# A change to a kernel

A Trainium2 kernel in raw Bass. Each change is traced through the code before it is run; then its result is given, and at the end why.

## The inputs

From the reference program:

~~~python
kernel_name = 'mk_sandwich_d1_jaxref_r8_6006b4'
~~~

The reference program's inputs, by name, type and shape:

~~~text
L0_attn_x: float32 [8, 256, 128]
L0_attn_qkv_w: float32 [384, 128]
L0_attn_out_w: float32 [128, 128]
L0_attn_hex_w: float32 [6, 128]
L0_attn_hamming_lambda_logit: float32 []
L0_attn_q6_w: float32 [6, 128]
L0_attn_transforms: float32 [7, 6, 6]
L0_attn_transform_weights: float32 [16, 7]
L0_attn_scale_logit: float32 []
L0_attn_sips_alpha: float32 [1]
L0_attn_sips_beta: float32 [1]
L0_ffn_Wqkv: float32 [6, 128, 3072]
L0_ffn_q_scale: float32 [6, 64]
L0_ffn_k_scale: float32 [6, 64]
L0_ffn_Wo: float32 [6, 1024, 128]
L0_ffn_ln_g: float32 [6, 128]
L0_ffn_ln_b: float32 [6, 128]
L0_ffn_W1: float32 [6, 128, 682]
L0_ffn_b1: float32 [6, 682]
L0_ffn_W2: float32 [6, 341, 128]
L0_ffn_b2: float32 [6, 128]
~~~

## The kernel

This version passes the check below. Parts that the changes do not touch are left out, as marked.

~~~python
from contextlib import ExitStack
import numpy as np
import concourse.bass as bass
from concourse import mybir
F32 = mybir.dt.float32
F32R = mybir.dt.float32r
BF16 = mybir.dt.bfloat16
I32 = mybir.dt.int32
ALU = mybir.AluOpType
ACT = mybir.ActivationFunctionType
AX = mybir.AxisListType
P = 128
B, T, D = 8, 256, 128
NT = B * T // P
TT = T // P
GH = 16
GD = D // GH
GC = GH // 4
NTR, NB = 7, 6
# ... lines 20 to 26 left out
DIN = D * 4 * 2 // 3
# ... lines 28 to 33 left out
UW = 512
UH = UW // HD
UNITS = tuple((i, j) for half in range(2) for j in (half, 2 + half) for i in range(TT))
NUN = len(UNITS)
RING = 4
NV = 2 * TT
NO = 4
# ... lines 41 to 44 left out
EPS = 1e-5
# ... lines 46 to 51 left out
class Steps:
    def __init__(self, eng, s):
        self.eng, self.s, self.before, self.here = eng, s, 0, 0
    def body(self, before):
        self.before, self.here = before, 0
    def then_wait(self, ins, apart=None):
        self.here += 1
        ins.then_inc(self.s, 1)
        if apart is None:
            self.eng.wait_ge(self.s, self.before + self.here)
        else:
            wait_apart(self.eng, apart, self.s, self.before + self.here)
# ... lines 64 to 67 left out
def rsqrt(nc, step, v, t, y, ready=None):
    step.then_wait(nc.vector.tensor_scalar(y.bitcast(I32), v.bitcast(I32), -0.5, float(RSQRT_MAGIC), ALU.mult, ALU.add))
    step.then_wait(nc.vector.tensor_tensor(t, v, y, ALU.mult))
    step.then_wait(nc.vector.tensor_tensor(t, t, y, ALU.mult))
    step.then_wait(nc.vector.tensor_scalar(t, t, -1.0, RSQRT_SCALE, ALU.add, ALU.mult))
    for k, term in enumerate(RSQRT_TERMS):
        step.then_wait(nc.vector.scalar_tensor_tensor(v, v if k else t, term, t, ALU.add, ALU.mult))
    last = nc.vector.scalar_tensor_tensor(y, v, 1.0, y, ALU.add, ALU.mult)
    if ready is None:
        step.then_wait(last)
    else:
        last.then_inc(ready, 1)
def token_norm(nc, dve, step, src, dst, stat, squared, squares_wanted, squares_ready, k):
    s, m, v, t, y = (stat[:, i, :] for i in range(5))
    step.then_wait(nc.vector.tensor_reduce(s, src, AX.X, ALU.add))
    step.then_wait(nc.vector.tensor_scalar(m, s, 1.0 / D, None, ALU.mult))
    nc.vector.tensor_tensor(dst, src, m.unsqueeze(2).to_broadcast([P, NT, D]), ALU.subtract).then_inc(squares_wanted, 1)
    dve.wait_ge(squares_ready, k)
    step.then_wait(nc.vector.tensor_reduce(s, squared, AX.X, ALU.add))
    step.then_wait(nc.vector.tensor_scalar(v, s, 1.0 / D, EPS, ALU.mult, ALU.add))
    rsqrt(nc, step, v, t, y)
    return y.unsqueeze(2).to_broadcast([P, NT, D])
def build_global(nc, x1, X, idf, idb, stage, x, g_qk, g_v, g_bits, g_out, g_tr, g_trw, g_scal, bit_eye, g_low, g_mask,
                 ident, w_qkv, w_loaded, scratch, inverses):
    ctx = ExitStack()
    with ctx:
        def sb(name, shape, dt=F32):
            return ctx.enter_context(nc.sbuf_tensor("g_" + name, shape, dt))
        def sem(name):
            return ctx.enter_context(nc.semaphore("g_" + name))
        xnT = sb("xnT", [P, NT, P])
        xh = sb("xh", [P, 2, 2 * T], F32R)
        xl = sb("xl", [P, 2, 2 * T], F32R)
        y = sb("y", [P, NT, D])
        stat = sb("stat", [P, 5, NT])
# ... lines 103 to 106 left out
        wv = sb("wv", [P, D])
        wout = sb("wout", [P, D])
# ... lines 109 to 114 left out
        val = sb("val", [P, 2, 2 * TT, GH, 32])
# ... lines 116 to 118 left out
        nmx = sb("nmx", [P, NQ, 4, TT])
# ... lines 120 to 132 left out
        rawb = ctx.enter_context(nc.psum_tensor("g_rawb", [P, 2, 512], F32))
# ... lines 134 to 137 left out
        x_loaded, id_loaded, w_in = sem("x_loaded"), sem("id_loaded"), sem("weights_loaded")
        dev_ready, squared, normed, step_s = sem("dev_ready"), sem("squared"), sem("normed"), sem("vector_step")
        xt_ready, xt_copied, cleared, w_split = sem("xT_ready"), sem("xT_copied"), sem("cleared"), sem("weights_split")
        half_tanh, tw_shifted, tw_exp, tw_ready = sem("half_tanh"), sem("tw_shifted"), sem("tw_exp"), sem("tw_ready")
        twT_ready, twT_copied, mixed, mix_ready, scal_ready = sem("twT_ready"), sem("twT_copied"), sem("mixed"), sem("mix_ready"), sem("scal_ready")
        mix_full, mix_high, pool_step = sem("mix_full"), sem("mix_high"), sem("pool_step")
        xs_ready, aux_ready, aux_high, aux_free = sem("xs_ready"), sem("aux_ready"), sem("aux_high"), sem("aux_free")
        bits_tanh, bits_high, bits_ready = sem("bits_tanh"), sem("bits_high"), sem("bits_ready")
        raw_ready, raw_tanh, scaled, add_ready, scored, exped = (
            sem("raw_ready"), sem("raw_tanh"), sem("scaled"), sem("addend_ready"), sem("scored"), sem("exped"))
        pT_ready, pT_copied, o_ready, o_copied = sem("pT_ready"), sem("pT_copied"), sem("o_ready"), sem("o_copied")
        o_stored, o_back, on_ready = sem("o_stored"), sem("o_back"), sem("on_ready")
        sums_back, sums_inverse, r_stored = sem("sums_back"), sem("sums_inverse"), sem("inverses_stored")
        LOADS, OUT_LAG = 11, 10
        thf, prf, pTf = (t[:].rearrange("p s h k -> p (s h k)") for t in (th, pr, pT))
        xin, squares = (f[:, 0:NT * D].rearrange("p (n d) -> p n d", d=D) for f in (thf, prf))
# ... lines 154 to 157 left out
        four = (rawb[:, 0, :], rawb[:, 1, :], addb[:, 0, :], addb[:, 1, :])
# ... lines 159 to 165 left out
        for p in range(NP):
            rest = projections(p + 1) if p + 1 < NP else []
            for Q in range(8 * p, 8 * p + 8):
                for at in "CAB":
                    if at == "C" and Q % 4 == 2 and Q >= OUT_LAG:
                        step_here = ("out", (Q - OUT_LAG) // 4, 0)
                    elif rest and (Q, at) != (8 * p, "B"):
# ... lines 173 to 175 left out
                    place[Q, at] = len(order)
# ... lines 177 to 189 left out
        def _(sp):
            sp.dma_start(x1[:], x.rearrange("(n p) d -> p n d", p=P)).then_inc(x_loaded, 16)
            sp.dma_start(idf[:], ident).then_inc(id_loaded, 16)
# ... lines 193 to 216 left out
        def _(pool):
            step = Steps(pool, pool_step)
            nc.gpsimd.memset(X[:, :, 0:1], 0.0)
            nc.gpsimd.memset(yf[0:KB, 0:2 * GC * P], 0.0).then_inc(cleared, 1)
            step.then_wait(nc.gpsimd.memset(val[:], 0.0))
# ... lines 222 to 224 left out
            nc.gpsimd.tensor_copy(idb[:], idf[:])
            nc.gpsimd.tensor_copy(wbits_h[:], wbits_in)
            step.then_wait(nc.gpsimd.tensor_copy(wqk_h[:], wqk_in))
            nc.gpsimd.tensor_tensor(wbits_l[:], wbits_in, wbits_h[:].bitcast(F32), ALU.subtract)
            nc.gpsimd.tensor_tensor(wqk_l[:], wqk_in, wqk_h[:].bitcast(F32), ALU.subtract).then_inc(w_split, 1)
            def split_x(p):
# ... lines 231 to 234 left out
                step.then_wait(nc.gpsimd.tensor_copy(xh[:, p % 2, :], src))
# ... lines 236 to 239 left out
            def normalize(b):
# ... lines 241 to 243 left out
                nc.gpsimd.tensor_tensor(on[:], oc[:], oden[:], ALU.mult).then_inc(on_ready, 1)
# ... lines 245 to 258 left out
        def _(act):
            def square(k):
                act.wait_ge(dev_ready, k)
                nc.scalar.activation(squares, xin, ACT.Square).then_inc(squared, 1)
            def aux_step(at):
                if at not in place:
                    return
                project(place[at])
# ... lines 267 to 276 left out
            def tanh(Q, t):
                act.wait_ge(raw_ready, 2 * Q + t + 1)
                nc.scalar.activation(th[:, Q % 2, :, columns(t)], rawb[:].rearrange(by_head, i=2)[:, :, 0:P + P * t], ACT.Tanh,
# ... lines 280 to 296 left out
            nc.scalar.activation(tw[:, 16:16 + NTR], tw[:, 8:8 + NTR], ACT.Exp, scale=1.0 / TEMP,
                                 accum_out=tw[:, 24:25]).then_inc(tw_exp, 1)
            for i in range(NT // 4):
                act.wait_ge(xt_ready, i + 1)
# ... lines 301 to 320 left out
            for i in range(NT // 4):
                act.wait_ge(xt_ready, NT // 4 + i + 1)
                nc.scalar.activation(X[:, 2 * i:2 * i + 2, 1:1 + T], four[i].rearrange("p (b t) -> p b t", b=2), ACT.Copy).then_inc(xt_copied, 1)
        @block.vector
        def _(dve):
            step = Steps(dve, step_s)
            dve.wait_ge(x_loaded, 16)
            r = token_norm(nc, dve, step, x1[:], xin, stat, squares, dev_ready, squared, 1)
            nc.vector.tensor_tensor(xin, xin, r, ALU.mult).then_inc(normed, 1)
            dve.wait_ge(w_in, 16 * (LOADS - 1))
            step.then_wait(nc.vector.tensor_reduce(tw[:, 25:26], tw[:, 0:NTR], AX.X, ALU.max))
            nc.vector.tensor_scalar(tw[:, 8:8 + NTR], tw[:, 0:NTR], tw[:, 25:26], None, ALU.subtract).then_inc(tw_shifted, 1)
            dve.wait_ge(half_tanh, 1)
            nc.vector.tensor_scalar(scal[:, 4:5], scal[:, 4:5], -0.25, -0.25, ALU.mult, ALU.add)
            nc.vector.tensor_scalar(scal[:, 5:6], scal[:, 5:6], -1.0 / NB, -1.0 / NB, ALU.mult, ALU.add)
            nc.vector.tensor_scalar(scal[:, 7:8], scal[:, 2:3], -1.0, None, ALU.mult)
            nc.vector.reciprocal(scal[:, 6:7], scal[:, 3:4]).then_inc(scal_ready, 1)
            dve.wait_ge(tw_exp, 1)
            step.then_wait(nc.vector.reciprocal(tw[:, 26:27], tw[:, 24:25]))
            nc.vector.tensor_scalar(tw[:, 32:32 + NTR], tw[:, 16:16 + NTR], tw[:, 26:27], None, ALU.mult).then_inc(tw_ready, 1)
# ... lines 341 to 345 left out
            for copy in range(3):
                at = 2 * NB * copy + NB
                last = nc.vector.tensor_scalar(mix_in.rearrange("p (h e) -> p h e", h=GH)[:, :, at:at + NB],
                                               ob[0:KB, 0:NB * GH].rearrange("p (e h) -> p h e", e=NB),
                                               scal[0:KB, 5:6], None, ALU.mult)
            step.then_wait(last)
            for e in range(2 * GC):
                last = nc.vector.scalar_tensor_tensor(mix_in[:, P * e:P * e + P], eye[:], scal[0:KB, 4:5],
                                                      mix_in[:, P * e:P * e + P], ALU.mult, ALU.add)
# ... lines 355 to 357 left out
            nc.vector.scalar_tensor_tensor(mix[:], mix_hi.bitcast(F32), low_rows[0:KB, 2:3], mix_in, ALU.mult, ALU.add).then_inc(mix_ready, 1)
            def aux_step(at):
                if at not in place:
                    return
                project(place[at])
            def project(k):
                kind, p, c = order[k]
                if kind == "bits":
# ... lines 366 to 368 left out
                    last = nc.vector.scalar_tensor_tensor(bits_s[:, p % 2, :], high[:, k % 3, :].bitcast(F32), low_rows[:, 3:4], bits[:],
                                                          ALU.mult, ALU.add)
# ... lines 371 to 373 left out
                elif kind == "val":
# ... lines 375 to 378 left out
                    nc.vector.tensor_copy(val[:, p % 2, :, :, 0:GD], aux_bank(k).rearrange("p (t h d) -> p t h d", t=2 * TT, h=GH)).then_inc(aux_free, 1)
                elif kind == "out":
                    dve.wait_ge(aux_ready, k + 1)
                    nc.vector.tensor_copy(y[:, TT * p:TT * p + TT, :], aux[:, 0:T].rearrange("p (t d) -> p t d", t=TT)).then_inc(aux_free, 1)
                else:
# ... lines 384 to 387 left out
                    nc.vector.scalar_tensor_tensor(dst[:, p % 2, c, :], high[:, k % 3, :].bitcast(F32), low_rows[:, low:low + 1], aux_bank(k),
                                                   ALU.mult, ALU.add).then_inc(aux_free, 1)
            def factor(Q, t):
                dve.wait_ge(raw_tanh, 2 * Q + t + 1)
                if t:
                    beside = th[:, Q % 2, :, P:2 * P]
                    nc.vector.tensor_scalar(beside, beside, scal[:, 7:8], None, ALU.mult)
                diagonal = th[:, Q % 2, :, 2 * P * t:2 * P * t + P]
                nc.vector.scalar_tensor_tensor(diagonal, diagonal, scal[:, 7:8], mask[:].unsqueeze(1).to_broadcast([P, 4, P]),
                                               ALU.mult, ALU.add).then_inc(scaled, 1)
            def score(Q, t):
                dve.wait_ge(scaled, 2 * Q + t + 1)
                dve.wait_ge(add_ready, 2 * Q + t + 1)
                for h in range(4):
                    s = th[:, Q % 2, h, columns(t)]
                    nc.vector.tensor_tensor_reduce(s, s, addb[:, h // 2, T * (h % 2):T * (h % 2) + P + P * t], 1.0, 3e38, ALU.add, ALU.min,
# ... lines 404 to 433 left out
            r = token_norm(nc, dve, step, y[:], xin, stat, squares, dev_ready, squared, 2)
            step.then_wait(nc.vector.tensor_tensor(xin, xin, r, ALU.mult))
            step.then_wait(nc.vector.tensor_tensor(x1[:], x1[:], xin, ALU.add))
            r = token_norm(nc, dve, step, x1[:], xin, stat, squares, dev_ready, squared, 3)
            nc.vector.tensor_tensor(xin, xin, r, ALU.mult).then_inc(normed, 1)
        @block.tensor
        def _(pe):
            mm = nc.tensor.matmul
            def to_features():
                for i in range(NT // 4):
                    for q in range(4):
                        last = nc.tensor.transpose(four[i][:, P * q:P * q + P], xin[:, 4 * i + q, :], idf[:])
                    last.then_inc(xt_ready, 1)
            def aux_step(at):
                if at not in place:
                    return
                k = place[at]
                pe.wait_ge(aux_free, k)
                project(k)
            def project(k):
                kind, p, c = order[k]
                bank, s = aux_bank(k), p % 2
                if kind == "bits" or kind == "qk":
                    pe.wait_ge(xs_ready, p + 1)
                    w_hi, w_lo = (wbits_h[:], wbits_l[:]) if kind == "bits" else (wqk_h[:, c, :], wqk_l[:, c, :])
                    mm(bank, w_hi, xh[:, s, :], start=True, stop=False)
                    mm(bank, w_hi, xl[:, s, :], start=False, stop=False)
                    last = mm(bank, w_lo, xh[:, s, :], start=False, stop=True)
                elif kind == "left":
                    pe.wait_ge(bits_ready, p + 1)
                    last = mm(bank, mix[:, P * c:P * c + P], bits_s[0:KB, s, :], start=True, stop=True)
                elif kind == "val":
                    for t in range(2 * TT):
                        last = mm(bank[:, D * t:D * t + D], xnT[:, 4 * p + t, :], wv[:], start=True, stop=True)
                else:
                    pe.wait_ge(on_ready, p + 1)
                    for t in range(TT):
                        last = mm(bank[:, D * t:D * t + D], on[:, P * t:P * t + P], wout[:], start=True, stop=True)
                last.then_inc(aux_ready, 1)
            def raw(Q, t):
                U, p, s, q, at = 2 * Q + t, Q // 8, Q // 8 % 2, Q % 4, T * (Q // 4 % 2)
# ... lines 475 to 478 left out
                for h in (0, 2, 1, 3):
                    c, r0 = 2 * (q // 2) + h % 2, 64 * (q % 2) + 32 * (h // 2)
                    rows = slice(r0, r0 + 32)
                    last = mm(rawb[:, h // 2, T * (h % 2):T * (h % 2) + T], qk[rows, s, c, at + P * t:at + P * t + P], qk[rows, s, GC + c, at:at + T],
                              start=True, stop=True, tile_position=(r0, 0))
                last.then_inc(raw_ready, 1)
            def addend(Q, t):
                U, s, c, at = 2 * Q + t, Q // 8 % 2, Q % 4, T * (Q // 4 % 2)
                if U:
                    pe.wait_ge(scored, 4 * U)
                for i in range(2):
                    for k in range(2):
                        rows = slice(64 * k, 64 * k + 64)
                        last = mm(addb[:, k, T * i:T * i + T], left[rows, s, 2 * c + i, at + P * t:at + P * t + P], bits_s[rows, s, at:at + T],
                                  start=True, stop=True, tile_position=(64 * k, 0))
                last.then_inc(add_ready, 1)
            def transpose_probs(Q, i):
# ... lines 496 to 498 left out
                for h in range(2):
                    for t in range(3):
                        last = nc.tensor.transpose(ptb[:, h, P * t:P * t + P], pr[:, Q % 2, 2 * i + h, P * t:P * t + P], idf[:])
                last.then_inc(pT_ready, 1)
            def weigh_values(Q):
# ... lines 504 to 506 left out
                s, t0 = Q // 8 % 2, TT * (Q // 4 % 2)
                for h in range(4):
                    mm(ob[32 * h:32 * h + 32, 0:T], val[:, s, t0, 4 * (Q % 4) + h, :], pT[:, Q % 2, h, 0:T], start=True, stop=False,
                       tile_position=(0, 32 * h))
                for h in range(4):
                    last = mm(ob[32 * h:32 * h + 32, P:T], val[:, s, t0 + 1, 4 * (Q % 4) + h, :], pT[:, Q % 2, h, T:GS], start=False, stop=True,
# ... lines 513 to 518 left out
            nc.tensor.transpose(ob[0:NTR, 0:GH], tw[:, 32:32 + NTR], idf[0:GH, 0:GH]).then_inc(twT_ready, 1)
            pe.wait_ge(w_in, 16 * (LOADS - 1))
            pe.wait_ge(twT_copied, 1)
            for e in range(NB):
                last = mm(ob[0:KB, GH * e:GH * e + GH], tr[:, e, :], twT[:], start=True, stop=True)
# ... lines 524 to 532 left out
            pe.wait_ge(xt_copied, NT // 4)
# ... lines 534 to 554 left out
def build_layers(nc, x1, X, idf, idb, stage, w_loaded, w_qkv, qk_scale, w_o, ffn_par, w_1, w_2, rot, w_mask, out):
    ctx = ExitStack()
    with ctx:
        def sb(name, shape, dt=F32):
            return ctx.enter_context(nc.sbuf_tensor(name, shape, dt))
        def sem(name):
            return ctx.enter_context(nc.semaphore(name))
        wh = sb("wh", [P, 3 * INNER], F32R)
        wl = sb("wl", [P, 3 * INNER], F32R)
        wo = sb("wo", [P, QC, D])
        w1 = sb("w1", [P, 2 * FC, P])
        w2 = sb("w2", [P, FC, D])
        fpar = sb("fpar", [P, 3 + 2 * FC])
        qks = sb("qks", [P, DEPTH, 2, HD])
        rotb = sb("rotb", [P, 2, TT, 2, HD])
        rots = sb("rots", [P, 2, TT, 2, HD])
# ... lines 571 to 574 left out
        part = sb("part", [P, NUN, UW])
        nrm = sb("nrm", [P, 3, NUN * UH + TT])
# ... lines 577 to 583 left out
        rden = sb("rden", [P, TT, GN])
        O = sb("O", [P, TT, H, HD])
# ... lines 586 to 589 left out
        dg = sb("dg", [P, TT, P])
        t1 = sb("t1", [P, T])
        xn = sb("xn", [P, T])
        center1 = sb("center1", [P, P])
# ... lines 594 to 596 left out
        stat = sb("stat", [P, 5, NT])
        rawb = ctx.enter_context(nc.psum_tensor("rawb", [P, 2, 512], F32))
        wide = ctx.enter_context(nc.psum_tensor("wide", [P, 2, 512], F32))
        scb = ctx.enter_context(nc.psum_tensor("scb", [P, 2, 512], F32))
        tb = ctx.enter_context(nc.psum_tensor("tb", [P, 2, 512], F32))
        const_in, wo_in, ffn_in = sem("constants_loaded"), sem("wo_loaded"), sem("ffn_weights_loaded")
        cleared, wmask_ready, center_set = sem("cleared"), sem("wmask_ready"), sem("center_set")
        v_step, p_step = sem("vector_step"), sem("pool_step")
        w_high, w_low, rot_ready = sem("w_high"), sem("w_low"), sem("rot_ready")
        xs_ready, raw_ready, squared, turned, added, norm_done = (
            sem("xs_ready"), sem("raw_ready"), sem("squared"), sem("turned"), sem("added"), sem("norm_done"))
        root_ready, scaled, tq_ready, tq_copied = sem("root_ready"), sem("qk_scaled"), sem("qkT_ready"), sem("qkT_copied")
        residual = sem("residual_added")
        v_ready, v_copied, v_moved = sem("v_ready"), sem("v_copied"), sem("v_moved")
        s_ready, centered, exped, pt_ready, pt_copied, o_ready, o_read = (
            sem("scores_ready"), sem("centered"), sem("exped"), sem("pT_ready"), sem("pT_copied"), sem("o_ready"), sem("o_read"))
        ot_ready, ot_copied, y_ready, xf_ready = sem("oT_ready"), sem("oT_copied"), sem("y_ready"), sem("xf_ready")
        mean_ready, dev_ready, dsq_ready, var_ready, dg_ready, rs_ready, xn_ready = (
# ... lines 615 to 632 stand in the diff
        def need_apart(eng, s, count):
            if not isinstance(count, int) or count > 0:
                wait_apart(eng, cleared, s, count)
        def probs_at(g, h):
            return h ^ g % 2
        def layers_begun(n):
            return (n + B - 1) // B
        def layer_of(n):
            return n // B
        def walk_layers(eng, step):
            step(0, 0, True, False, False, False, first=0)
            step(1, 1, True, True, False, False)
            step(2, 2, True, True, True, False)
            with eng.Fori(3, B - 1) as b:
                step(b, b, True, True, True, True)
            step(B - 1, B - 1, True, True, True, True, following=1)
            with eng.Fori(1, DEPTH - 1) as l:
                step(l * B, 0, True, True, True, True, first=l)
                with eng.Fori(1, B - 1) as b:
                    step(l * B + b, b, True, True, True, True)
                step(l * B + B - 1, B - 1, True, True, True, True, following=l + 1)
            step(LAST - B, 0, True, True, True, True, first=DEPTH - 1)
            with eng.Fori(1, B) as b:
# ... lines 656 to 662 stand in the diff
            step(1, 1, True, True, False, False)
            step(2, 2, True, True, True, False)
            with eng.Fori(3, B) as b:
                step(b, b, True, True, True, True)
            with eng.Fori(1, DEPTH) as l:
                top(l)
                with eng.Fori(0, B) as b:
# ... lines 670 to 676 stand in the diff
            sp.sem_inc(x_updated, B)
            sp.sem_inc(hid_ready, UP)
            for dst, src in ((rotb[:], rot), (qks[:], qk_scale), (mask_in, w_mask)):
                sp.dma_start(dst, src).then_inc(const_in, 16)
            def load_ffn(l):
                for dst, src in ((w1[:], w_1), (w2[:], w_2), (fpar[:], ffn_par)):
                    sp.dma_start(dst, src[l]).then_inc(ffn_in, 16)
            def layer(l, more):
                move_values(l * B)
                if more:
                    sp.wait_ge(w_low, sp.to_reg(WPARTS * (l + 1)))
# ... lines 688 to 691 left out
                sp.wait_ge(x_updated, sp.to_reg(B + l * B))
# ... lines 693 to 712 left out
        def _(pool):
            step_p = Steps(pool, p_step)
            nc.gpsimd.memset(ones[:], 1.0)
            nc.gpsimd.memset(center1[:], -1.0 / D).then_inc(center_set, 1)
            pool.wait_ge(center_set, 1)
            nc.gpsimd.tensor_tensor(center1[:], center1[:], idf[:], ALU.add)
# ... lines 719 to 729 left out
            def prepare(n, b):
                step_p.body(n * BODY)
                wait_apart(pool, cleared, x_updated, n + 1)
                need_apart(pool, v_ready, n * NV)
                need_apart(pool, added, n * NUN)
                nc.gpsimd.tensor_copy(xh[0:64, WIN:WIN + T], X[0:64, b, 1:1 + T])
                step_p.then_wait(nc.gpsimd.tensor_copy(xh[64:P, WIN:WIN + T], X[64:P, b, 0:T]), cleared)
                nc.gpsimd.tensor_tensor(xl[0:64, WIN:WIN + T], X[0:64, b, 1:1 + T], xh[0:64, WIN:WIN + T].bitcast(F32), ALU.subtract)
                nc.gpsimd.tensor_tensor(xl[64:P, WIN:WIN + T], X[64:P, b, 0:T], xh[64:P, WIN:WIN + T].bitcast(F32),
                                        ALU.subtract).then_inc(xs_ready, 1)
                assert step_p.here == BODY
            def split_low(l, k):
                at = slice(UW * PARTS[k], UW * PARTS[k] + UW)
                pool.wait_ge(w_high, l * WPARTS + k + 1)
                nc.gpsimd.tensor_tensor(wl[:, at], stage[:, at], wh[:, at].bitcast(F32), ALU.subtract).then_inc(w_low, 1)
            def add_turned(n, u):
                pool.wait_ge(turned, n * NUN + u + 1)
                if u == 0:
                    pool.wait_ge(xs_ready, n + 1)
                need(pool, tq_ready, (n - 1) * NUN + u + 1)
                dst = part[:, u, :].rearrange("p (h s e) -> p h s e", s=2, e=HD // 2)
                c, s = (cs[:, u % RING, k, :].rearrange("p (h s e) -> p h s e", s=2, e=HD // 2) for k in range(2))
                nc.gpsimd.tensor_tensor(dst[:, :, 0, :], c[:, :, 0, :], s[:, :, 1, :], ALU.add)
                nc.gpsimd.tensor_tensor(dst[:, :, 1, :], c[:, :, 1, :], s[:, :, 0, :], ALU.add).then_inc(added, 1)
            def apply_norms(a, u, F):
                pool.wait_ge(root_ready, a + 1)
                pool.wait_ge(added, a * NUN + u + 1)
# ... lines 757 to 759 left out
                nc.gpsimd.tensor_tensor(p3, p3, nrm[:, 2, UH * u:UH * u + UH].unsqueeze(2).to_broadcast([P, UH, HD]),
                                        ALU.mult).then_inc(scaled, 1)
            def top(l):
                pass
            def step(n, b, F, A, C, E, first=None, following=None):
                later = first is not None and not (isinstance(first, int) and first == 0)
                if F:
                    prepare(n, b)
                if isinstance(first, int) and first == 0:
                    pool.wait_ge(xs_ready, 1)
                    for k in range(WPARTS):
                        split_low(0, k)
                if A:
                    apply_norms(n-1, 0, F)
                    apply_norms(n-1, 1, F)
                    apply_norms(n-1, 2, F)
                    apply_norms(n-1, 3, F)
                if F:
                    add_turned(n, 0)
                    add_turned(n, 1)
                if A:
                    apply_norms(n-1, 4, F)
                    apply_norms(n-1, 5, F)
                    apply_norms(n-1, 6, F)
                if F:
                    add_turned(n, 2)
                if A:
                    apply_norms(n-1, 7, F)
                if F:
                    add_turned(n, 3)
                    add_turned(n, 4)
                if later:
                    for k in range(3, WPARTS):
                        split_low(first, k)
                if following is not None:
                    for k in range(3):
                        split_low(following, k)
                if F:
                    add_turned(n, 5)
                    add_turned(n, 6)
                    add_turned(n, 7)
            walk_layers(pool, step)
        @block.scalar
        def _(act):
            def top(l):
                pass
            def square(n, u):
                act.wait_ge(raw_ready, n * NUN + u + 1)
                if u % 2 == 0:
                    need(act, norm_done, n * (NUN // 2) + u // 2 - 1)
                nc.scalar.activation(sq[:, u % RING, :], rawb[:, u % 2, :], ACT.Square).then_inc(squared, 1)
            def copy_qk(a, u):
                i, j = UNITS[u]
                act.wait_ge(tq_ready, a * NUN + u + 1)
# ... lines 814 to 817 left out
                nc.scalar.activation(dst, wide[:, u % 2, :].rearrange("p (c t) -> p c t", c=4), ACT.Copy).then_inc(tq_copied, 1)
            def copy_values(n, j):
# ... lines 820 to 822 left out
                half, i = j // TT, j % TT
# ... lines 824 to 832 left out
            def copy_oT(t, k):
                if k == 0:
                    need(act, y_ready, t)
                act.wait_ge(ot_ready, t * NO + k + 1)
                i, c = k % 2, 4 * (k // 2)
                if i == 0:
                    dst, src = OT[:, c:c + 4, 0:P], wide[:, 0, :].rearrange("p (c q) -> p c q", c=4)
                else:
                    dst = OT[:, c:c + 4, P:T].rearrange("p c (a q) -> p c a q", a=2)
                    src = wide[:, 1, :].rearrange("p (c a q) -> p c a q", c=4, a=2)[:, :, ::-1, :]
                nc.scalar.activation(dst, src, ACT.Copy).then_inc(ot_copied, 1)
            def diagonals(r, n):
                act.wait_ge(root_ready, n)
                for i in range(TT):
                    last = nc.scalar.activation(dg[:, i, :], idf[:], ACT.Copy, scale=nrm[:, 2, NORMS + i:NORMS + i + 1])
                last.then_inc(dg_ready, 1)
            def split_high(l, k):
                if k == 0:
                    act.wait_ge(w_loaded, 16 * (l + 1))
                if not isinstance(l, int) or l > 0:
                    if k < 4:
                        act.wait_ge(raw_ready, l * B * NUN - NUN + 2 * k + 2)
                    else:
                        act.wait_ge(v_ready, l * B * NV - NV + 2 * (k - 4) + 2)
                at = slice(UW * PARTS[k], UW * PARTS[k] + UW)
                nc.scalar.activation(wh[:, at], stage[:, at], ACT.Copy).then_inc(w_high, 1)
            def align(t, bt):
                act.wait_ge(residual, t + 1)
                need(act, mean_ready, t)
                nc.scalar.activation(xf[0:64, :], X[0:64, bt, 1:1 + T], ACT.Copy)
                nc.scalar.activation(xf[64:P, :], X[64:P, bt, 0:T], ACT.Copy).then_inc(xf_ready, 1)
# ... lines 864 to 867 left out
            def square_dev(t):
                act.wait_ge(dev_ready, t + 1)
                need(act, var_ready, t)
                nc.scalar.activation(dsq[:], dev[:], ACT.Square, scale=D ** -0.5).then_inc(dsq_ready, 1)
# ... lines 872 to 877 left out
            def step(n, b, F, A, C, E, first=None, following=None):
# ... lines 879 to 943 left out
                        split_high(following, k)
                if A:
                    probs(a, 2)
                    copy_pT(a, 2)
                if F:
                    square(n, 6)
                if A:
                    probs(a, 3)
                    copy_pT(a, 3)
                if F:
                    copy_values(n, 0)
# ... lines 955 to 965 stand in the diff
            A_BODY = 2 * NG
            E_BODY = 1
            a_step = sem("vector_attention_step")
            e_step = sem("vector_ffn_step")
            step_a, step_e = Steps(dve, a_step), Steps(dve, e_step)
            def scale_rotation(l, k):
                if k == 0:
                    dve.wait_ge(const_in, 16 * CONSTS)
                nc.vector.tensor_tensor(
                    rots[:, k, :, :, :].rearrange("p i c d -> p (i c) d"), rotb[:, k, :, :, :].rearrange("p i c d -> p (i c) d"),
                    qks[:, bass.ds(l, 1), k, :].to_broadcast([P, 2 * TT, HD]), ALU.mult).then_inc(rot_ready, 1)
# ... lines 977 to 979 left out
            def rotate(n, u):
                i, j = UNITS[u]
                dve.wait_ge(squared, n * NUN + u + 1)
                need(dve, added, n * NUN + u + 1 - RING)
                dst = cs[:, u % RING, :, :].rearrange("p k (h d) -> p k h d", d=HD)
                src = rawb[:, u % 2, :].rearrange("p (h d) -> p h d", d=HD).unsqueeze(1).to_broadcast([P, 2, UH, HD])
                tab = rots[:, j // 2, i, :, :].unsqueeze(2).to_broadcast([P, 2, UH, HD])
                nc.vector.tensor_tensor(dst, src, tab, ALU.mult).then_inc(turned, 1)
            def sum_squares(n, u):
                dve.wait_ge(squared, n * NUN + u + 2)
                nc.vector.tensor_reduce(nrm[:, 0, UH * u:UH * u + 2 * UH],
                                        sq[:, u % RING:u % RING + 2, :].rearrange("p k (h d) -> p (k h) d", d=HD), AX.X, ALU.add).then_inc(norm_done, 1)
            def roots(n, t, F, C):
                lo, hi = 0 if F else NORMS, NORMS + TT if C else NORMS
                v, s, y = (nrm[:, i, lo:hi] for i in range(3))
                if F:
                    dve.wait_ge(norm_done, (n + 1) * (NUN // 2))
                    need(dve, scaled, n * NUN)
                    last = nc.vector.tensor_scalar(nrm[:, 0, 0:NORMS], nrm[:, 0, 0:NORMS], NORM_FLOOR, None, ALU.max)
                if C:
                    dve.wait_ge(var_ready, t + 1)
                    last = nc.vector.tensor_scalar(nrm[:, 0, NORMS:NORMS + TT], tb[:, 0, 0:TT], EPS, None, ALU.add)
                step_v.then_wait(last)
                rsqrt(nc, step_v, v, s, y, root_ready)
                wait_apart(dve, cleared, root_ready, n + 1)
            def center(a, g):
# ... lines 1006 to 1008 left out
                step_a.then_wait(nc.vector.tensor_reduce(mx[:, g % 2, :], s3, AX.X, ALU.max))
                nc.vector.tensor_tensor(pr[:, g % 2, :].rearrange("p (u k) -> p u k", u=NB32), s3,
                                        mx[:, g % 2, :].unsqueeze(2).to_broadcast([P, NB32, KW]), ALU.subtract).then_inc(centered, 1)
            def take_o(a, g):
                dve.wait_ge(o_ready, a * NG + g + 1)
                if g == 0:
                    need(dve, ot_ready, a * NO)
                ov = wide[:, :, 0:GN * VW].rearrange("p i (h v) -> p i h v", h=GN)
                step_a.then_wait(nc.vector.reciprocal(rden[:].unsqueeze(3), ov[:, :, :, HD:VW]))
                nc.vector.tensor_tensor(O[:, :, GN * g:GN * g + GN, :], ov[:, :, :, 0:HD],
                                        rden[:].unsqueeze(3).to_broadcast([P, TT, GN, HD]), ALU.mult).then_inc(o_read, 1)
            def add_attention(t, bt):
                dve.wait_ge(y_ready, t + 1)
                nc.vector.tensor_tensor(X[:, bt, 1:1 + T], X[:, bt, 1:1 + T], tb[:, 1, 0:T], ALU.add).then_inc(residual, 1)
            def norm_x(r):
# ... lines 1024 to 1026 left out
                step_e.then_wait(nc.vector.tensor_tensor(t1[:], dev[:], tb[:, 0, 0:T], ALU.mult))
                nc.vector.tensor_scalar(xn[:], t1[:], fpar[:, 0:1], fpar[:, 1:2], ALU.mult, ALU.add).then_inc(xn_ready, 1)
            def gate(r, j):
                dve.wait_ge(gelu_ready, r * FC + j + 1)
                nc.vector.scalar_tensor_tensor(hid[:, j, :], tb[:, j % 2, T:2 * T], fpar[:, 3 + j:4 + j], gl[:, j % 2, :],
                                               ALU.add, ALU.mult).then_inc(hid_ready, 1)
            def add_ffn(r, br):
                dve.wait_ge(y2_ready, r + 1)
                nc.vector.scalar_tensor_tensor(X[:, br, 1:1 + T], tb[:, 0, 0:T], fpar[:, 2:3], X[:, br, 1:1 + T],
                                               ALU.add, ALU.add).then_inc(x_updated, 1)
            def step(n, b, F, A, C, E, first=None):
                a, t, r = n - 1, n - 2, n - 3
                bt, br = (b + B - 2) % B, (b + B - 3) % B
                step_v.body(n * V_BODY)
# ... lines 1041 to 1092 left out
                assert step_a.here == (A_BODY if A else 0) and step_v.here == (V_BODY if F or C else 0)
                assert step_e.here == (E_BODY if E else 0)
            dve.wait_ge(cleared, 1)
            step(0, 0, True, False, False, False, first=0)
            step(1, 1, True, True, False, False)
            step(2, 2, True, True, True, False)
            with dve.Fori(3, B) as b:
                step(b, b, True, True, True, True)
            with dve.Fori(1, DEPTH) as l:
                step(l * B, 0, True, True, True, True, first=l)
                with dve.Fori(1, B) as b:
                    step(l * B + b, b, True, True, True, True)
            step(LAST, 0, False, True, True, True)
# ... lines 1106 to 1117 stand in the diff
            def top(l):
                pass
            def raw(n, l, u):
                i, j = UNITS[u]
                if u == 0:
                    pe.wait_ge(xs_ready, n + 1)
                if u % 2 == 0:
                    pe.wait_ge(w_low, WPARTS * l + 1 + u // 2)
                need(pe, squared, n * NUN + u - 1)
                need(pe, turned, n * NUN + u - 1)
                ps, cols = rawb[:, u % 2, :], slice(UW * j, UW * j + UW)
                x_hi, x_lo = xh[:, WIN + P * i:WIN + P * i + P], xl[:, WIN + P * i:WIN + P * i + P]
                mm(ps, x_hi, wh[:, cols], start=True, stop=False)
                mm(ps, x_hi, wl[:, cols], start=False, stop=False)
                mm(ps, x_lo, wh[:, cols], start=False, stop=True).then_inc(raw_ready, 1)
            def values(n, l, j):
                half, i = j // TT, j % TT
# ... lines 1135 to 1142 left out
                mm(ps, x_hi, wh[:, cols], start=True, stop=False)
                mm(ps, x_hi, wl[:, cols], start=False, stop=False)
                mm(ps, x_lo, wh[:, cols], start=False, stop=True).then_inc(v_ready, 1)
            def transpose_qk(a, u, C):
                pe.wait_ge(scaled, a * NUN + u + 1)
                if u < 2:
                    if C:
                        pe.wait_ge(ot_copied, (a - 1) * NO + 3 + u)
                else:
                    pe.wait_ge(tq_copied, a * NUN + u - 1)
                for c in range(4):
                    last = nc.tensor.transpose(wide[:, u % 2, P * c:P * c + P], part[:, u, P * c:P * c + P], idf[:])
# ... lines 1155 to 1157 left out
            def scores(a, pair):
                wait_apart(pe, cleared, tq_copied, a * NUN + (NUN // 2 if pair == 0 else NUN))
# ... lines 1160 to 1164 left out
                for g in groups:
                    for h in range(GN):
                        r0, m0 = score_tile(g, h)
                        mm(scb[m0:m0 + WIN, g % 2, :], idb[r0:r0 + HD, r0:r0 + WIN], wmask[r0:r0 + HD, :], start=True, stop=False,
                           tile_position=(r0, m0))
                for at, u in enumerate(BLOCKS):
                    for g in groups:
                        for h in range(GN):
                            c, (r0, m0) = 2 * g + h // 2, score_tile(g, h)
                            last = mm(scb[m0:m0 + WIN, g % 2, KW * at:KW * at + KW], qT[r0:r0 + HD, c, WIN * u:WIN * u + WIN],
                                      kT[r0:r0 + HD, c, WIN * u:WIN * u + KW], start=False, stop=at == NB32 - 1, tile_position=(r0, m0))
                        if at == NB32 - 1:
                            last.then_inc(s_ready, 1)
            def transpose_probs(a, g):
                pe.wait_ge(exped, a * NG + g + 1)
                for u in range(NU):
                    last = nc.tensor.transpose(scb[:, g % 2, P * u:P * u + P], pr[:, g % 2, P * u:P * u + P], idf[:])
                last.then_inc(pt_ready, 1)
            def weigh_values(a, g):
                wait_apart(pe, cleared, pt_copied, a * NG + g + 1)
                if g == 0:
                    pe.wait_ge(tq_copied, (a + 1) * NUN)
# ... lines 1187 to 1189 left out
                for h in range(GN):
                    p0 = WIN * probs_at(g, h)
                    for at, u in enumerate(BLOCKS):
                        k0, q0 = KW * (at % 2), WIN * (u % 4 ^ 2 * (u // 4))
                        last = mm(wide[q0:q0 + WIN, u // 4, VW * h:VW * h + VW], pT[k0:k0 + KW, g % 2, at // 2, p0:p0 + WIN],
                                  V[k0:k0 + KW, at // 2, GN * g + h, :], start=True, stop=True, tile_position=(k0, q0))
                last.then_inc(o_ready, 1)
            def transpose_o(t, k):
                if k == 0:
                    pe.wait_ge(o_read, (t + 1) * NG)
                elif k >= 2:
                    pe.wait_ge(ot_copied, t * NO + k - 1)
                i, c0 = k % 2, 4 * (k // 2)
                for c in range(c0, c0 + 4):
                    last = nc.tensor.transpose(wide[:, k % 2, P * (c - c0):P * (c - c0) + P],
                                               O[:, i, 2 * c:2 * c + 2, :].rearrange("p h d -> p (h d)"), idf[:])
                last.then_inc(ot_ready, 1)
            def project_out(t, half):
# ... lines 1208 to 1210 left out
                pe.wait_ge(ot_copied, t * NO + 2 * half + 2)
                for c in range(4 * half, 4 * half + 4):
                    last = mm(tb[:, 1, 0:T], wo[:, c, :], OT[:, c, :], start=c == 0, stop=c == QC - 1)
                if half == 1:
                    last.then_inc(y_ready, 1)
            def means(t, E):
# ... lines 1217 to 1219 left out
                mm(tb[:, 1, 0:T], center1[:], xf[:], start=True, stop=True).then_inc(mean_ready, 1)
            def variances(t, E):
                if E:
                    pe.wait_ge(x_updated, B + t)
                pe.wait_ge(dsq_ready, t + 1)
                for i in range(TT):
                    last = mm(tb[:, 0, i:i + 1], dsq[:, P * i:P * i + P], ones[:, 0:1], start=True, stop=True)
                last.then_inc(var_ready, 1)
            def spread_root(r):
                pe.wait_ge(dg_ready, r + 1)
                for i in range(TT):
                    last = mm(tb[:, 0, P * i:P * i + P], ones[:], dg[:, i, :], start=True, stop=True)
                last.then_inc(rs_ready, 1)
            def hidden(r, j, C):
                if j == 0:
                    pe.wait_ge(ffn_in, 16 * FFN_PARTS * layers_begun(r + 1))
                    pe.wait_ge(xn_ready, r + 1)
                if j == 1:
                    if C:
                        pe.wait_ge(residual, r + 2)
                elif j == 2:
                    pe.wait_ge(hid_ready, UP + r * FC + 1)
                mm(tb[:, j % 2, 0:T], w1[:, FC + j, :], xn[:], start=True, stop=True)
                mm(tb[:, j % 2, T:2 * T], w1[:, j, :], xn[:], start=True, stop=True).then_inc(h_ready, 1)
            def ffn_out(r):
                pe.wait_ge(hid_ready, UP + (r + 1) * FC)
                for j in range(FC):
                    last = mm(tb[:, 0, 0:T], w2[:, j, :], hid[:, j, :], start=j == 0, stop=j == FC - 1)
                last.then_inc(y2_ready, 1)
            def step(n, b, F, A, C, E):
# ... lines 1250 to 1265 left out
                if E:
                    spread_root(r)
# ... lines 1268 to 1272 left out
                if E:
                    hidden(r, 0, C)
                if A:
                    transpose_qk(a, 2, C)
                if E:
                    hidden(r, 1, C)
# ... lines 1279 to 1284 left out
                if E:
                    hidden(r, 2, C)
# ... lines 1287 to 1303 left out
                if E:
                    ffn_out(r)
# ... lines 1306 to 1314 left out
                    transpose_probs(a, 2)
                if F:
                    raw(n, l, 7)
                if A:
                    weigh_values(a, 2)
                    transpose_probs(a, 3)
                if F:
                    values(n, l, 0)
                if A:
                    weigh_values(a, 3)
                if F:
# ... lines 1326 to 1338 stand in the diff
            return ctx.enter_context(nc.sbuf_tensor(name, shape, dt))
        x1 = sb("x1", [P, NT, D])
        X = sb("X", [P, B, 1 + T])
        idf = sb("idf", [P, P])
        idb = sb("idb", [P, P], BF16)
        stage = sb("stage", [P, 3 * INNER])
        w_loaded = ctx.enter_context(nc.semaphore("w_loaded"))
        scratch = nc.dram_tensor("scratch", (P, GC * T), F32, kind="Internal").ap()
        inverses = nc.dram_tensor("inverses", (4, GC * T), F32, kind="Internal").ap()
        build_global(nc, x1, X, idf, idb, stage, a["x"], a["g_qk"], a["g_v"], a["g_bits"], a["g_out"], a["g_tr"], a["g_trw"],
                     a["g_scal"], a["bit_eye"], a["g_low"], a["g_mask"], a["ident"], a["w_qkv"], w_loaded, scratch, inverses)
        build_layers(nc, x1, X, idf, idb, stage, w_loaded, a["w_qkv"], a["qk_scale"], a["w_o"], a["ffn_par"], a["w_1"], a["w_2"],
                     a["rot"], a["w_mask"], out)
def constants():
# ... lines 1353 to 1374 left out
    def by_token(first, second):
        return np.concatenate([first, second], 0).T.reshape(TT, P, HD)
# ... lines 1377 to 1380 left out
def lay_out(i):
    f = np.float32
    i = {k: np.asarray(v) for k, v in i.items()}
    a = dict(x=i["L0_attn_x"].reshape(B * T, D))
    wt = i["L0_attn_qkv_w"].T
    g_qk = np.zeros((P, 2 * GC, 4, 32), f)
    heads = wt[:, 0:2 * D].reshape(P, 2, 2, 2, 2, 2, GD).transpose(0, 1, 2, 5, 3, 4, 6).reshape(P, 2 * GC, 4, GD)
# ... lines 1388 to 1390 left out
    a["g_v"] = wt[:, 2 * D:]
    g_bits = np.zeros((P, 2, 64), f)
    for at in range(0, KB, 2 * NB):
        g_bits[:, :, at:at + NB] = i["L0_attn_hex_w"].T[:, None, :]
        g_bits[:, :, at + NB:at + 2 * NB] = i["L0_attn_q6_w"].T[:, None, :]
# ... lines 1396 to 1407 left out
    a["w_o"] = i["L0_ffn_Wo"].reshape(DEPTH, QC, P, D).transpose(0, 2, 1, 3)
    w_1 = np.zeros((DEPTH, D, 2, FC * P), f)
    w_1[:, :, :, 0:DIN] = i["L0_ffn_W1"].reshape(DEPTH, D, 2, DIN)
    a["w_1"] = w_1.reshape(DEPTH, D, 2 * FC, P)
    w_2 = np.zeros((DEPTH, FC * P, D), f)
    w_2[:, 0:DIN] = i["L0_ffn_W2"]
    a["w_2"] = w_2.reshape(DEPTH, FC, P, D).transpose(0, 2, 1, 3)
# ... lines 1415 to 1421 left out
def kernel(**inputs):
# ... lines 1423 to 1427 left out
    out = nc.dram_tensor("out_dram", (B * T, D), F32, kind="ExternalOutput").ap()
    build(nc, aps, out)
    r = run_bass_kernel_spmd(nc, [{k + "_dram": v for k, v in arrays.items()}], core_ids=[0])
    return r.results[0]["out_dram"].reshape(B, T, D)
~~~

## The check

Each version is built for the chip and then run in the instruction-level simulator with its race detector on. The run must end, and the outputs must be finite and agree with the reference within bounds. A version can fail by a data race, a semaphore race, a deadlock, NaN or inf, wrong values, a read of memory that it has not written, or a refusal by the build. The simulator fills memory that was never written with NaN and refuses most reads of bytes that still belong to an earlier tile.

## Change 1, to the kernel above

~~~diff
--- before.py
+++ after.py
@@ -615,18 +615,18 @@
             sem("mean_ready"), sem("dev_ready"), sem("dsq_ready"), sem("var_ready"), sem("diagonal_ready"), sem("rstd_ready"), sem("xn_ready"))
         h_ready, gelu_ready, hid_ready, y2_ready, x_updated = (
             sem("hidden_ready"), sem("gelu_ready"), sem("gated"), sem("ffn_ready"), sem("x_updated"))
-        xt_ready, fdev_ready, fsquared, finished, stored = (
-            sem("xT_ready"), sem("final_dev_ready"), sem("final_squared"), sem("finished"), sem("stored"))
+        xt_ready, fsquared, finished, stored = sem("xT_ready"), sem("final_squared"), sem("finished"), sem("stored")
         LAST = DEPTH * B
+        EARLY = 6 * TT
         NORMS = NUN * UH
         V_BODY = 1 + RSQRT_STEPS - 1
         CONSTS, FFN_PARTS, WPARTS, VMOVES = 3, 3, 6, 3
         PARTS = (0, 2, 1, 3, 4, 5)
         partf = part[:].rearrange("p a t -> p (a t)")
         mask_in = partf[:, NUN * UW - NB32 * KW:NUN * UW]
-        fdev = partf[:, 0:NT * D].rearrange("p (n d) -> p n d", d=D)
-        fy = partf[:, NT * D:2 * NT * D].rearrange("p (n d) -> p n d", d=D)
         fsq = stage[:, 0:NT * D].rearrange("p (n d) -> p n d", d=D)
+        def centered_tile(k):
+            return (rawb, wide)[k // 8][:, k // 4 % 2, P * (k % 4):P * (k % 4) + P]
         def need(eng, s, count):
             if not isinstance(count, int) or count > 0:
                 eng.wait_ge(s, count)
@@ -656,7 +656,6 @@
                 step(LAST - B + b, b, True, True, True, True)
             step(LAST, 0, False, True, True, True)
             step(LAST + 1, 1, False, False, True, True)
-            step(LAST + 2, 2, False, False, False, True)
         def walk(eng, top, step):
             top(0)
             step(0, 0, True, False, False, False)
@@ -670,7 +669,6 @@
                     step(l * B + b, b, True, True, True, True)
             step(LAST, 0, False, True, True, True)
             step(LAST + 1, 1, False, False, True, True)
-            step(LAST + 2, 2, False, False, False, True)
         block = ctx.enter_context(nc.Block())
         @block.sync
         def _(sp):
@@ -955,11 +953,16 @@
                     square(n, 7)
                     copy_values(n, 1)
             walk_layers(act, step)
-            act.wait_ge(fdev_ready, 1)
-            nc.scalar.activation(fsq, fdev, ACT.Square).then_inc(fsquared, 1)
+            step(LAST + 2, 2, False, False, False, True)
+            for k in range(NT):
+                act.wait_ge(xt_ready, k // TT + 1)
+                nc.scalar.activation(fsq[:, k, :], centered_tile(k), ACT.Square, accum_out=stat[:, 0, k:k + 1]).then_inc(fsquared, 1)
+            tokens = out.rearrange("(n p) d -> p n d", p=P)
             act.wait_ge(finished, 1)
-            act.dma_start(out.rearrange("(n p) d -> p n d", p=P), x1[:]).then_inc(stored, 16)
-            act.wait_ge(stored, 16)
+            act.dma_start(tokens[:, 0:EARLY, :], x1[:, 0:EARLY, :]).then_inc(stored, 16)
+            act.wait_ge(finished, 2)
+            act.dma_start(tokens[:, EARLY:NT, :], x1[:, EARLY:NT, :]).then_inc(stored, 16)
+            act.wait_ge(stored, 32)
         @block.vector
         def _(dve):
             step_v = Steps(dve, v_step)
@@ -1106,12 +1109,14 @@
             step(LAST + 1, 1, False, False, True, True)
             step(LAST + 2, 2, False, False, False, True)
             step_v.body((LAST + 2) * V_BODY)
-            for i in range(NT // 4):
-                dve.wait_ge(xt_ready, i + 1)
-                step_v.then_wait(nc.vector.tensor_copy(fy[:, 4 * i:4 * i + 4, :], (rawb, wide)[i // 2][:, i % 2, :].rearrange("p (n d) -> p n d", n=4)))
-            f = token_norm(nc, dve, step_v, fy, fdev, stat, fsq, fdev_ready, fsquared, 1)
-            step_v.then_wait(nc.vector.tensor_tensor(fdev, fdev, f, ALU.mult))
-            nc.vector.tensor_tensor(x1[:], x1[:], fdev, ALU.add).then_inc(finished, 1)
+            for lo, hi in ((0, EARLY), (EARLY, NT)):
+                total, v, t, y = (stat[:, q, lo:hi] for q in (0, 2, 3, 4))
+                dve.wait_ge(fsquared, hi)
+                step_v.then_wait(nc.vector.tensor_scalar(v, total, 1.0 / D, EPS, ALU.mult, ALU.add))
+                rsqrt(nc, step_v, v, t, y)
+                for k in range(lo, hi):
+                    last = nc.vector.scalar_tensor_tensor(x1[:, k, :], centered_tile(k), stat[:, 4, k:k + 1], x1[:, k, :], ALU.mult, ALU.add)
+                last.then_inc(finished, 1)
         @block.tensor
         def _(pe):
             mm = nc.tensor.matmul
@@ -1326,13 +1331,25 @@
                     values(n, l, 1)
             pe.wait_ge(wmask_ready, 1)
             walk(pe, top, step)
-            pe.wait_ge(x_updated, B + LAST)
-            for i in range(NT // 4):
-                for q in range(4):
-                    k = 4 * i + q
-                    last = nc.tensor.transpose((rawb, wide)[i // 2][:, i % 2, P * q:P * q + P],
-                                               X[:, k // TT, 1 + P * (k % TT):1 + P * (k % TT) + P], idf[:])
+            def center_tokens(b):
+                pe.wait_ge(x_updated, LAST + b + 1)
+                for k in range(TT * b, TT * b + TT):
+                    at = 1 + P * (k % TT)
+                    last = mm(centered_tile(k), X[:, b, at:at + P], center1[:], start=True, stop=True)
                 last.then_inc(xt_ready, 1)
+            r = LAST - 1
+            spread_root(r)
+            hidden(r, 0, False)
+            hidden(r, 1, False)
+            hidden(r, 2, False)
+            pe.wait_ge(squared, LAST * NUN)
+            pe.wait_ge(turned, LAST * NUN)
+            pe.wait_ge(ot_copied, LAST * NO)
+            for b in range(4):
+                center_tokens(b)
+            ffn_out(r)
+            for b in range(4, B):
+                center_tokens(b)
 def build(nc, a, out):
     with ExitStack() as ctx:
         def sb(name, shape, dt=F32):
~~~

### Trace

1. Hunks in order.
   - Names: `fdev_ready` is dropped. `EARLY = 6 * TT` is 12. `fdev` and `fy` go. `centered_tile(k)` maps 16 tiles of 128 columns onto `rawb` and `wide`.
   - `walk_layers` and `walk` lose `step(LAST + 2, ...)`.
   - ScalarE: its own `step(LAST + 2, ...)`, then 16 Square instructions from PSUM into `fsq` with `accum_out` in `stat[:, 0, k]`. Two output DMAs follow.
   - VectorE: two groups (0 to 12, 12 to 16) of variance, `rsqrt` and scaled add into `x1`.
   - TensorE: explicit `spread_root`, `hidden`, `ffn_out`, and `center_tokens(b)` matmuls in place of the transposes.

2. Does removing the last step lose work? On Pool, the printed `step` tests only F, A, `first` and `following`, so an E-only step emitted nothing. ScalarE calls it explicitly, and VectorE already has its own call. TensorE writes `spread_root(r)`, `hidden(r, 0..2, False)` and `ffn_out(r)` with `r = LAST - 1`, which equals n-3 for n = LAST+2. DIN = 341, so three blocks of 128 cover it. Some lines of the TensorE `step` are left out; the printed E calls all reappear.

3. Is the arithmetic right? `center1` starts at -1/D and gains `idf`, so it is I - 1/D. `mm(centered_tile(k), X[:, b, at:at + P], center1[:])` computes X-slice transposed times that: tokens on partitions, each feature minus its mean. For k = 0, at = 1; for k = 15, b = 7 and at = 129, ending at column 257 of the 1+T = 257 columns. The sum of squares times 1/D plus EPS is the variance. The final instruction gives centered times y plus `x1`. Values agree with the removed norm.

4. Does each centred batch read a finished X? `x_updated` starts at B through `sem_inc`, and each `add_ffn` adds one. Batch b of the last layer is finished at B + (LAST - B) + b + 1 = LAST + b + 1, exactly the wait. For b = 7 it is LAST + 8, and `ffn_out(r)` is issued before that wait.

5. Could this deadlock? Batches 0 to 3 need only updates from earlier feed-forward steps. `hidden(r, 2, ...)` needs the gate of j = 0, which VectorE reaches in its own last step. `squared`, `turned` and `ot_copied` reach LAST*NUN, LAST*NUN and LAST*NO during the walk. ScalarE performs the last GELU work before its Square loop, and TensorE waits on no Square. No cycle appears.

6. Are old PSUM readers finished before the overwrite? The `rawb` readers are `square` and `rotate`, covered by `squared` and `turned`. The last `wide` reader is `copy_oT`, covered by `ot_copied`; earlier users precede it in the attention chain. The bank used by `values` is in lines left out.

7. Operands and memory. `scalar_tensor_tensor(x1..., centered_tile(k), stat[:, 4, k:k+1], x1...)` has one PSUM tensor and one SBUF tensor, plus a pointer scalar: legal for VectorE. `stat[:, 0, k]` is written by `accum_out` before `dve.wait_ge(fsquared, hi)` passes. `y` is written by `rsqrt`, whose last instruction is waited on because `ready` is None. `fsq` overlays `stage`; the weight splits that read it feed matmuls that precede the final centring. Each matmul starts afresh, so clearing written-bits across a bank harms no partial sum.

8. Output DMAs. The first reads `x1[:, 0:12]` after `finished` 1, while VectorE writes `x1[:, 12:16]`: disjoint. Both add 16 to `stored`, but the only wait is for 32, the full total of both. Two transfers sharing a counter therefore cannot satisfy it early.

9. Which banks do the tiles take? By `(rawb, wide)[k // 8][:, k // 4 % 2, ...]`: tiles 0-3 `rawb` bank 0, 4-7 `rawb` bank 1, 8-11 `wide` bank 0, 12-15 `wide` bank 1. A batch is two tiles, so two batches share a bank. The removed code raised `xt_ready` once per four transposes, one whole bank. The new `last.then_inc(xt_ready, 1)` comes once per two tiles, half a bank.

10. What orders the second half's writes against ScalarE's reads of the first half? After batch 0, `xt_ready` is 1 and `act.wait_ge(xt_ready, k // TT + 1)` releases Squares of tiles 0 and 1 in `rawb` bank 0. TensorE meanwhile meets only `pe.wait_ge(x_updated, LAST + 2)`, already true, and writes tiles 2 and 3 in the same bank. No TensorE wait on `fsquared` exists. Columns differ, but the Trainium skill's PSUM page states that two engines on one bank and quadrant collide even at disjoint columns, and that the hardware does not stall.

11. Does timing or another wait close it? ScalarE may still be in the last GELU while TensorE writes batch 1; that is luck, not an order. The same gap recurs for batches 2/3, 4/5 and 6/7. For 6/7, tiles 12 and 13 are released at `xt_ready` 7, while batch 7 waits for the last `add_ffn` and can arrive during those Squares. Nothing links `add_ffn` to them.

12. VectorE against the rest: the early group reads tiles 0-11 after `fsquared` 12, leaving only `wide` bank 1 to the other engines. The late group waits for 16. That boundary is clean, so the open pair is TensorE writes against ScalarE reads. The printed `rotate` waits on `squared`, which keeps VectorE and ScalarE reads of one `rawb` bank apart, a discipline the new code lacks here.

13. Weighing: arithmetic, semaphore totals, operand rules and progress close. The remaining fault is the unordered PSUM bank sharing of step 10, present in all four banks. A pass stays possible if disjoint columns are accepted; the forecast is a PSUM bank conflict reported as a data race.

Verdict before the run: it fails with a data race (chance of passing: 36 in 100).

### Result

The version failed with a data race.

~~~text
PsumBankConflict: PSUM bank conflict (core 0): Activation READ(rawb) and the earlier PE WRITE(rawb) both use PSUM bank 0, partitions 0-31, and nothing orders them: the earlier instruction is PE instruction #20276 and engine Activation is only synchronized with PE instructions through #20274.
Prior Instruction I-10583 :  PE Matmult out=[dt.float32@rawb_set+384:[[1024, 128], [1, 128]]] in=[dt.float32@center1_set:[[128, 128], [1, 128]], dt.float32@X_set+386:[[2056, 128], [1, 128]]] start_tensor_calc=True stop_tensor_calc=True tile_size=(128, 128) tile_position=(0, 0)  update:S[xT_ready]++1
Current Instruction I-6885 : ACT Activation wait:S[xT_ready]>=1 out=[dt.float32@stage_set:[[3072, 128], [1, 128]], dt.float32@stat_set:[[80, 128], [1, 1]]] in=[dt.float32@rawb_set:[[1024, 128], [1, 128]], 0, 1, 0] func=ActivationFunctionType.Square  update:S[final_squared]++1
~~~

## Trying a fix

Step 10 holds: PE #20276 is the batch 1 matmul into `rawb_set+384` (tile 3, X offset 257 + 129 = 386), while the Square of tile 0 waits only for `xT_ready` 1, through #20274. Each Square needs both batches of its bank; waiting there covers all four banks without stalling TensorE.

~~~diff
--- before.py
+++ after.py
@@ -956,5 +956,5 @@
             step(LAST + 2, 2, False, False, False, True)
             for k in range(NT):
-                act.wait_ge(xt_ready, k // TT + 1)
+                act.wait_ge(xt_ready, (k // 4 + 1) * (4 // TT))
                 nc.scalar.activation(fsq[:, k, :], centered_tile(k), ACT.Square, accum_out=stat[:, 0, k:k + 1]).then_inc(fsquared, 1)
             tokens = out.rearrange("(n p) d -> p n d", p=P)
~~~

The waits become 2, 4, 6 and 8, each reached after the last TensorE write to that bank; TensorE makes eight increments and waits for no Square, so no cycle forms. VectorE still starts at `fsquared` 12 and 16, on banks ScalarE has left. The remaining risk is a second hidden fault in left-out lines, such as the bank of `values` or a wait in the removed TensorE step; `ot_copied` probably orders the former. Chance of passing: 90 in 100.

The patched version passed the check.

The run confirms that the wait for both batches of a bank cures the fault; on a chip the patched version was not run. No Square now starts while the second batch of its bank is due, so tiles 12 and 13 wait for batch 7. The forecast's remark on `values` guessed at left-out lines.

## Why change 1 failed

The deciding rule, that two engines may not use one PSUM bank and quadrant unordered, even in disjoint columns, is in the message and on the Trainium skill's PSUM page. Before the change, `xt_ready` rose once per four transposes, a whole bank, and VectorE waited for `i + 1` before copying bank i. By that page, accesses that overlap in time on a chip raise `PSUM_COLLISION`, and the colliding reads mostly return wrong data (not run).

The trace in hindsight. The verdict before the run was right. Step 10 decided it, with step 9's half-bank count.

Step 12 ends on a false phrase. The new code does not lack the order that keeps VectorE and ScalarE reads of one bank apart: `dve.wait_ge(fsquared, hi)` gives it, as the same step says. What is missing is an order between TensorE writes and ScalarE reads.

The message settles step 13's doubt about disjoint columns: they do conflict. Step 11's recurrence in the other three banks is not named by the message; the code shows it, and the patched version closes it by the same line. Steps 2 and 6 leaned on left-out lines, and both said so: step 2 for the TensorE `step`, step 6 for `values`.

To carry over. When a change makes a producer signal after part of a PSUM bank, check that each read by another engine is ordered against every write still due in the same bank and quadrant, not just those to its own columns: the read waits for the write, or the write waits for the read.
